# A change to a kernel

A Trainium2 kernel in raw Bass. Each change is traced through the code before it is run; then its result is given, and at the end why.

## The inputs

The reference program's inputs, by name, type and shape:

~~~text
L0_attn_x: float32 [2, 2048, 512]
L0_attn_Wq: float32 [512, 2048]
L0_attn_Wk: float32 [512, 2048]
L0_attn_Wv: float32 [512, 2048]
L0_attn_Wa: float32 [512, 16]
L0_attn_ba: float32 [16]
L0_attn_Wb: float32 [512, 16]
L0_attn_bb: float32 [16]
L0_attn_Wg: float32 [512, 2048]
L0_attn_Wo: float32 [2048, 512]
L0_attn_qcw: float32 [2048, 4]
L0_attn_qcb: float32 [2048]
L0_attn_kcw: float32 [2048, 4]
L0_attn_kcb: float32 [2048]
L0_attn_vcw: float32 [2048, 4]
L0_attn_vcb: float32 [2048]
L0_attn_ln_w: float32 [128]
L0_attn_ln_b: float32 [128]
L0_ffn_topk_idx: int32 [2, 256, 4]
L0_ffn_topk_weight: float32 [2, 256, 4]
L0_ffn_gate_weight: float32 [16, 352, 512]
L0_ffn_up_weight: float32 [16, 352, 512]
L0_ffn_down_weight: float32 [16, 512, 352]
~~~

## The kernel

This version passes the check below. Parts that the changes do not touch are left out, as marked.

~~~python
from contextlib import ExitStack
import concourse.bass as bass
import concourse.mybir as mybir
F32 = mybir.dt.float32
F32R = mybir.dt.float32r
I32 = mybir.dt.int32
ALU = mybir.AluOpType
ACT = mybir.ActivationFunctionType
P = 128
B, T, HID = 2, 2048, 512
H, D = 16, 128
KS = 4
NT = B * T
KC = HID // P
C = 128
G = 4
GT = G * C
GROUPS = T // GT
NG = NT // GT
NH = B * H
E, I, TOPK = 16, 352, 4
# ... lines 22 to 24 left out
SB = 16
TB = 32
NB = P // SB
STEPS = 38
UNROLL = 3
CHAIN = {1: 0, 6: 1, 8: 2, 11: 3, 15: 4, 18: 5, 19: 6, 22: 7, 23: 8, 26: 9, 30: 10, 36: 11}
PIECES = [len(range(-(-48 * i // STEPS), -(-48 * (i + 1) // STEPS))) for i in range(STEPS)]
PJ_OF = [[0, 1, 2, 0], [1, 2, 0, 1], [2, 0, 1, 2], [0, 1, 2, 1]]
# ... lines 33 to 43 left out
PLACE_AT = {30: (0, 1), 7: (2, 3)}
TN_PLACE_AT = 6
# ... lines 46 to 51 stand in the diff
def wait(eng, sem, value):
    if isinstance(value, int) and value <= 0:
        return
    eng.wait_ge(sem, value)
def fixed(eng, value, most):
    return value if isinstance(value, int) else eng.snap(eng.to_reg(value), max_val=most)
def loop(eng, n, turn):
    turn(0)
    with eng.Fori(1, n) as i:
        turn(i)
def program(nc, x, Wq, Wk, Wv, Wab, bab, Wg, Wo, taps, ln_w, ln_b, topk_idx, topk_weight, gate_up, down, out):
# ... lines 63 to 70 stand in the diff
        scale_d = nc.dram_tensor("scale_d", (NG, H, GT), F32, kind="Internal").ap()
        oT_d = nc.dram_tensor("oT_d", (NH, P, T), F32, kind="Internal").ap()
        base_d = nc.dram_tensor("base_d", (P // SB, 2, SB, G * SB), F32, kind="Internal").ap()
        x_rows = x.rearrange("b t n -> (b t) n")
        out_rows = out.rearrange("b t n -> (b t) n")
        ident = sb("ident", [P, 2, P])
        pow_half = sb("pow_half", [P, G])
        moe = sb("moe", [P, GT // P, HID])
        bank = [ctx.enter_context(nc.psum_tensor(f"bank{i}", [P, 512], F32)) for i in range(8)]
        x0 = (sb("x0_hi", [P, KC, GT], F32R), sb("x0_lo", [P, KC, GT], F32R))
# ... lines 81 to 92 stand in the diff
    TT = GT // P
    with ExitStack() as ctx:
        def sb(name, shape, dt=F32):
            return ctx.enter_context(nc.sbuf_tensor(name, shape, dt))
        def sem(name):
            return ctx.enter_context(nc.semaphore(name))
        x_hi, x_lo = x0
        w_hi, w_lo = w_cut
# ... lines 101 to 133 left out
        x_loaded = sem("x_loaded")
# ... lines 135 to 138 left out
        xn_done = sem("xn_done")
# ... lines 140 to 163 left out
        h_done = sem("h_done")
        h_hi_done = sem("h_hi_done")
# ... lines 166 to 171 stand in the diff
        END = E // 2 - 1
        def parts(g):
            return (x_hi, x_lo) if isinstance(g, int) and g == 0 else (xT_hi, xT_lo)
        block = ctx.enter_context(nc.Block())
        @block.sync
        def _(sp):
            def load_x(g):
                sp.dma_start(x_in[:], x_rows[bass.ds(g * GT, GT), :].rearrange("(i p) n -> p i n", p=P))\
                  .then_inc(x_loaded, 16)
            def load_expert(i):
                e = fixed(sp, i & (E - 1), E - 1)
                wait(sp, gu_lo_done, i)
                sp.dma_start(gu_raw[:], gate_up[bass.ds(e, 1)].rearrange("o (k p) n -> p (o k) n", p=P))\
                  .then_inc(gu_loaded, 16)
                wait(sp, dn_lo_done, i)
                sp.dma_start(dn_raw[:, 0:2], down[bass.ds(e, 1), 0:2 * P].rearrange("o (k p) n -> p (o k) n", p=P))\
                  .then_inc(dn_loaded, 16)
                sp.dma_start(dn_raw[0:I - 2 * P, 2], down[bass.ds(e, 1), 2 * P:I].rearrange("o p n -> (o p) n"))\
                  .then_inc(dn_loaded, 16)
            def store(g):
                hi, lo = parts(g)
                wait(sp, hi_done, g * TT + TT)
                sp.dma_start(xT_hi_d[bass.ds(g, 1)].rearrange("o p k t -> (o p) k t"), hi[:].bitcast(F32))\
                  .then_inc(xT_stored, 16)
                wait(sp, ab_done, g + 1)
                wait(sp, lo_done, g * TT + TT)
                sp.dma_start(xT_lo_d[bass.ds(g, 1)].rearrange("o p k t -> (o p) k t"), lo[:].bitcast(F32))\
                  .then_inc(xT_stored, 16)
                for part, dst in enumerate(gates_d[0:2]):
                    sp.dma_start(dst[bass.ds(g, 1)].rearrange("o h t -> (o h) t"), ab[part * H:(part + 1) * H, :])\
                      .then_inc(ab_stored, 16)
                wait(sp, gam_done, (g + 1) * G)
                sp.dma_start(gates_d[2][bass.ds(g, 1)].rearrange("o h t -> (o h) t"), gam[:].rearrange("h c t -> h (c t)"))\
                  .then_inc(ab_stored, 16)
# ... lines 206 to 211 stand in the diff
            wait(sp, dn_cleared, 1)
            load_expert(0)
# ... lines 214 to 224 stand in the diff
                load_expert(2 * j + 2)
                store(j)
            wait(sp, xn_done, END * TT)
            load_expert(2 * END + 1)
            load_x(END)
# ... lines 230 to 235 stand in the diff
            pool.memset(ident[:], 0.0).then_inc(const_built, 1)
            pool.memset(pow_half[:], -0.5).then_inc(const_built, 1)
            wait(pool, const_built, 2)
            for c in range(2):
                pool.affine_select(out=ident[:, c], in_=ident[:, c], compare_op=ALU.not_equal, fill=1.0, base=0,
# ... lines 241 to 243 left out
            def cut_low(e, q):
                wait(pool, dn_hi_done, e + 1)
                pool.tensor_tensor(dn_lo[:, q], dn_raw[:], dn_hi[:, q].bitcast(F32), ALU.subtract)\
                    .then_inc(dn_lo_done, 1)
            def deviation(g):
                wait(pool, veps_done, 2 * g + 2)
                pool.tensor_tensor(rstd[:], veps[:], pow_half[:], ALU.pow).then_inc(rstd_done, 1)
            def low(g, tiles):
                hi, lo = parts(g)
                for i in tiles:
# ... lines 254 to 257 left out
                    pool.tensor_tensor(lo[:, :, cols], xT[:, :, cols], hi[:, :, cols].bitcast(F32),
                                       ALU.subtract).then_inc(lo_done, 1)
# ... lines 260 to 266 stand in the diff
                        n = IC[m][1]
# ... lines 268 to 273 stand in the diff
                        cut_low(e + 1, 1 - q)
                    if group and q == 0:
# ... lines 276 to 283 stand in the diff
                pool.tensor_tensor(w_lo[:, i], w_raw[:, i], w_hi[:, i].bitcast(F32), ALU.subtract).then_inc(w_lo_done, 1)
            turn(END, final=True)
        @block.vector
        def _(dve):
            def statistics(g):
                last = TT - 1
                for i in range(TT):
                    if i == 0:
                        wait(dve, x_loaded, g * 16 + 16)
# ... lines 293 to 335 left out
            def cut_low(e, q):
                wait(dve, gu_hi_done, e + 1)
                dve.tensor_tensor(gu_lo[:, q], gu_raw[:], gu_hi[:, q].bitcast(F32), ALU.subtract)\
                   .then_inc(gu_lo_done, 1)
            cut_low(0, 0)
            gammas(0)
            def turn(j, group=True, final=False):
                for q in range(2):
                    e = 2 * j + q
                    for m in range(NM):
                        n = IC[m][1]
                        wait(dve, gated_done, NM * e + m + 1)
                        wait(dve, h_lo_done, NM * e)
                        dve.tensor_tensor(h[0:n, m], gated[0:n, m % 2], bank[2 * (m % 2) + 1][0:n, :], ALU.mult)\
                           .then_inc(h_done, 1)
                    if not (final and q == 1):
                        cut_low(e + 1, 1 - q)
                    if group and q == 0:
                        statistics(j)
                    if final and q == 1:
                        gammas(j)
                    for t in range(TT):
                        wait(dve, down_done, TT * e + t + 1)
                        wait(dve, moe_done, TT * e + 1)
                        dve.scalar_tensor_tensor(out=moe[:, t], in0=DOWN[t][:], scalar=route[:, t, bass.ds(e, 1)],
                                                 in1=moe[:, t], op0=ALU.mult, op1=ALU.add).then_inc(moe_done, 1)
                    if group and q == 0:
                        normalise(j)
                    if group and q == 1 and not final:
                        gammas(j)
# ... lines 366 to 370 left out
        def _(act):
            def cut_high(e, q):
                wait(act, gu_loaded, 16 * e + 16)
                act.activation(gu_hi[:, q], gu_raw[:], ACT.Copy).then_inc(gu_hi_done, 1)
                wait(act, dn_loaded, 32 * e + 32)
                act.activation(dn_hi[:, q], dn_raw[:], ACT.Copy).then_inc(dn_hi_done, 1)
            def take(g, tiles):
                for i in tiles:
# ... lines 379 to 386 left out
                    act.activation(parts(g)[0][:, :, cols], tile, ACT.Copy).then_inc(hi_done, 1)
            def gates(g):
                wait(act, z_done, g + 1)
                wait(act, ab_stored, g * 64)
                act.activation(ab[:], PREP[0][0:2 * H, :], ACT.Sigmoid, bias=bab_s[:, 0:1]).then_inc(ab_done, 1)
            take(0, range(TT))
# ... lines 393 to 399 stand in the diff
                        n = IC[m][1]
                        wait(act, gu_done, NM * e + m + 1)
                        wait(act, h_done, NM * e + max(m - 1, 0))
                        act.activation(gated[0:n, m % 2], bank[2 * (m % 2)][0:n, :], ACT.Silu).then_inc(gated_done, 1)
# ... lines 404 to 417 stand in the diff
                act.activation(w_hi[:, i], w_raw[:, i], ACT.Copy).then_inc(w_hi_done, 1)
            turn(END, final=True)
        @block.tensor
        def _(pe):
            def turn_tiles(g, tiles):
                for i in tiles:
                    wait(pe, xn_done, g * TT + i + 1)
# ... lines 425 to 440 left out
            def turn(j, group=True, final=False):
                for q in range(2):
# ... lines 443 to 445 left out
                    for m in range(NM):
# ... lines 447 to 450 left out
                        for u in range(2):
                            dst = bank[2 * (m % 2) + u][0:n, :]
# ... lines 453 to 466 left out
                    for m in range(NM):
# ... lines 468 to 472 left out
                        for t in range(TT):
                            dst, rows = DOWN[t][:], slice(t * P, (t + 1) * P)
# ... lines 475 to 480 left out
                    if group and q == 1 and not final:
                        gates(j)
            turn(0, group=False)
# ... lines 484 to 490 stand in the diff
        def sb(name, shape, dt=F32):
            return ctx.enter_context(nc.sbuf_tensor(name, shape, dt))
        def sem(name):
            return ctx.enter_context(nc.semaphore(name))
# ... lines 495 to 497 left out
        sel = sb("sel", [P, G, SB])
# ... lines 499 to 506 stand in the diff
        conv = [sb(f"conv{i}", [P, GT + KS - 1]) for i in range(3)]
# ... lines 508 to 530 left out
        TT = sb("TT", [P, 3, G, C])
# ... lines 532 to 534 left out
        S = sb("S", [P, D])
# ... lines 536 to 542 left out
        on = sb("on", [P, G, D])
        oT = sb("oT", [P, GT])
        oG = sb("oG", [P, GT])
        PJ, WL, WH, TR, CO = bank[0:3], bank[3], bank[4], bank[5], bank[6:8]
# ... lines 547 to 549 left out
        x_loaded = [sem(f"hx_loaded{g}") for g in range(GROUPS)]
        w_loaded = [sem(f"w_loaded{i}") for i in range(NPROJ)]
        tap_loaded = sem("tap_loaded")
        alpha_loaded = [sem(f"alpha_loaded{i}") for i in range(2)]
        beta_loaded = [sem(f"beta_loaded{i}") for i in range(2)]
# ... lines 555 to 560 stand in the diff
        mid_done = sem("mid_done")
# ... lines 562 to 568 left out
        silu_done = sem("silu_done")
        tanh_done = sem("tanh_done")
# ... lines 571 to 584 left out
        whi_done = sem("whi_done")
        wlo_done = sem("wlo_done")
# ... lines 587 to 598 left out
        conv_done = sem("conv_done")
# ... lines 600 to 613 left out
        def turns(eng, turn):
# ... lines 615 to 617 left out
            turn(eng, -1, 3, 11, False, True, True, True, True, False)
            for g in range(GROUPS):
                turn(eng, 0, g, g, True, True, True, True, True, g > 0)
            with nc.Fori(1, NH - 1, UNROLL, engines=bass.OrderedEngineSet([eng.engine]), hint_back_edge=True) as h3:
                for j in range(UNROLL):
# ... lines 623 to 630 stand in the diff
            return at
# ... lines 632 to 637 left out
        def cut_head(hh, g):
# ... lines 639 to 645 stand in the diff
        def _(sp):
            def load_x(b, g):
                group = b * GROUPS + g
                sp.dma_start(x_hi[g][:].bitcast(F32), xT_hi_d[group]).then_inc(x_loaded[g], 16)
                sp.dma_start(x_lo[g][:].bitcast(F32), xT_lo_d[group]).then_inc(x_loaded[g], 16)
            def load_w(i, h):
                sp.dma_start(w_raw[:, i], weights[i][:, bass.ds(h * D, D)].rearrange("(k p) n -> p k n", p=P))\
                  .then_inc(w_loaded[i], 16)
# ... lines 654 to 675 left out
            def spread(hh, g, d):
                at = counter(hh, g)
                for half in range(2):
                    if half == 0:
                        sp.wait_ge(lc_done, at(1, d + 1))
                    sp.dma_start(base_d[:, half], Lc[:].rearrange("p c t -> p (c t)")).then_inc(base_stored, 16)
                sp.wait_ge(base_stored, at(32, d + 1))
# ... lines 683 to 689 stand in the diff
                if not (isinstance(hh, int) and after[0] >= NH):
                    wait(sp, s_done, at(4, 0, 1))
                    load_gamma(*after)
# ... lines 693 to 700 stand in the diff
                    sp.wait_ge(decay_done, at(1, 5))
# ... lines 702 to 708 stand in the diff
                        sp.wait_ge(wlo_done, hh * NPROJ + (i + 1))
# ... lines 710 to 715 stand in the diff
                    sp.dma_start(oT_d[bass.ds(where, 1), :, gw * GT:(gw + 1) * GT].rearrange("o p t -> (o p) t"), oG[:])\
                      .then_inc(o_stored, 16)
# ... lines 718 to 721 left out
            sp.dma_start(lnw[:], ln_w).then_inc(ln_loaded, 16)
            sp.dma_start(lnb[:], ln_b).then_inc(ln_loaded, 16)
# ... lines 724 to 745 left out
            for g in range(GROUPS):
                turn(H - 2, g, x_next={1: 0, 2: 1, 3: 2}.get(g))
            for g in range(GROUPS):
                turn(H - 1, g, x_next={0: 3}.get(g))
            batch[0] = 1
            with sp.Fori(H, NH - 2) as hh:
# ... lines 752 to 762 stand in the diff
            n = 0
# ... lines 764 to 766 left out
            pool.memset(oT[:, 0:P], 0.0).then_inc(built, 1)
            pool.memset(q_gamma[:, 0, 0:1], 0.0).then_inc(x_loaded[0], 32)
# ... lines 769 to 771 left out
            part = oT[:, 0:P].rearrange("p (q r) -> p q r", r=TB)[:, :, 0:SB]
            pool.memset(part, 1.0).then_inc(built, 1)
            n += 1
            blocks = same[:].rearrange("p (q r) -> p q r", r=SB)
# ... lines 776 to 789 left out
            def cut_low(i, value):
# ... lines 791 to 797 stand in the diff
                    if s in SOLVE_AT and (proj if s > STEPS // 2 else inv):
# ... lines 799 to 837 left out
                    if ln and s == OG_AT:
                        pool.wait_ge(oT_done, at(1, 0))
                        wait(pool, o_stored, at(16, -1))
                        pool.wait_ge(gate_done, at(1, 0))
                        pool.tensor_tensor(oG[:], oT[:], gT[:, (n - 1) % 6], ALU.mult).then_inc(oG_done, 1)
# ... lines 843 to 848 stand in the diff
            dve.memset(S[:], 0.0).then_inc(s_done, 1)
            for c in range(G):
                dve.tensor_reduce(sel[:, c], ident[:, 0].rearrange("p (q i) -> p i q", i=SB), mybir.AxisListType.X,
                                  ALU.add).then_inc(sel_built, 1)
# ... lines 853 to 855 left out
            dve.tensor_reduce(same_c[:], same[:].rearrange("p (q t) -> p t q", t=TB), mybir.AxisListType.X, ALU.add)\
               .then_inc(compact_built, 1)
# ... lines 858 to 864 stand in the diff
                    if late and s == AT_AT:
# ... lines 866 to 870 left out
                    if g == 0 and s == 0 and proj and not (isinstance(hh, int) and hh < 0):
# ... lines 872 to 877 stand in the diff
                        for c in range(G):
                            dve.bn_stats(stats[:, c], o[:, (g - 1) % 2, c]).then_inc(stats_done, 1)
                    if ln and s == K_AT:
                        dve.wait_ge(stats_done, at(4, 0))
                    if late and s == K_AT:
# ... lines 883 to 966 left out
        def _(act):
            def cut_high(i, loads):
                act.wait_ge(w_loaded[i], loads)
# ... lines 970 to 976 stand in the diff
                w32 = WH[:, GT // 2:GT // 2 + GT // 8].rearrange("p (c t) -> p c t", c=G // 2)
                for s in range(STEPS):
                    if s == VSILU_AT and inv:
                        act.wait_ge(conv_done, at(9, 4))
                        wait(act, v_turned, at(1, 1))
                        act.activation(vT[:, n % 3], conv[2][:, 0:GT], ACT.Silu, bias=tap[:, 2, KS:KS + 1])\
                           .then_inc(silu_done, 1)
                        act.wait_ge(proj_done, at(NPROJ, 4))
# ... lines 985 to 1070 left out
                    if proj and s == QSILU_AT:
# ... lines 1072 to 1074 left out
                        act.activation(qT[:, (n + 4) % 3], conv[1][:, 0:GT], ACT.Silu, bias=tap[:, 1, KS:KS + 1])\
                           .then_inc(silu_done, 1)
                    if ln and s == OT_AT:
                        act.wait_ge(o_turned, at(1, 0))
                        wait(act, oG_done, at(1, -1))
                        act.activation(oT[:], TR[:], ACT.Identity, bias=lnb[:, 0:1], scale=lnw[:, 0:1])\
                           .then_inc(oT_done, 1)
                    if (g, s) in CUT_AT and cut_head(hh, g) is not None:
                        i = CUT_AT[g, s]
# ... lines 1084 to 1093 stand in the diff
                def bank_waits(i):
                    back, user = PJ_FREED[g][i]
                    if user == 3:
                        wait(pe, tanh_done, at(1, 5 - back))
                    else:
                        wait(pe, conv_done, at(9, 4 - back, 3 * user + 3))
                def project_some(pieces):
                    for _ in range(pieces):
                        i, j = divmod(sent[0], 3 * KC)
                        k, part = divmod(j, 3)
                        sent[0] += 1
                        dst = PJ[PJ_OF[g][i]][:]
                        if j == 0:
                            bank_waits(i)
                            if i == 0 and not (isinstance(hh, int) and hh < 0 and g == 0):
                                pe.wait_ge(x_loaded[g], (((hh + 1) >> 4) + 1) * 32)
                            if not (isinstance(hh, int) and hh < 0):
# ... lines 1111 to 1116 stand in the diff
                    if v == 0 and inv:
                        pe.wait_ge(tn_done, at(2, 3, 1))
                        if late:
                            pe.wait_ge(at_done, at(1, 2))
                    if v == 0 and mid:
# ... lines 1122 to 1170 left out
                def chain_step(k):
                    c, r = divmod(k, 3)
                    w = CO[c % 2]
                    first, final = g == 0 and c == 0, g == 3 and c == 3
# ... lines 1175 to 1204 left out
                for s in range(STEPS):
                    if late and s == A_AT:
                        pe.wait_ge(silu_done, at(3, 1, 2))
# ... lines 1208 to 1212 left out
                        last.then_inc(a_done, 1)
                    if s in VISIT_AT:
# ... lines 1215 to 1224 stand in the diff
                        if inv:
                            pe.wait_ge(lt_done, at(1, 4))
                        wait(pe, oT_done, at(1, -1))
                        for c in range(G - 1 if g == 2 else G):
                            last = pe.transpose(TR[:, chunk(c)], kT[:, (n + 1) % 6, chunk(c)], ident[:, 0])
                        last.then_inc(k_turned, 1)
                    if late and s == VT_AT:
                        pe.wait_ge(silu_done, at(3, 2))
# ... lines 1233 to 1246 left out
                    if ln and s == ON_TURN_AT:
# ... lines 1248 to 1250 left out
                        elif late:
                            pe.wait_ge(v_done, at(1, 2))
                        wait(pe, oT_done, at(1, -1))
                        for c in range(G):
# ... lines 1255 to 1278 stand in the diff
        o_lo_done = sem("o_lo_done")
        tile_done = sem("tile_done")
        x_moe_done = sem("x_moe_done")
# ... lines 1282 to 1333 stand in the diff
        @block.vector
        def _(dve):
# ... lines 1336 to 1342 stand in the diff
                if isinstance(j, int) and j < MOE_PAIRS:
                    dve.tensor_tensor(x_t[:, q], x_t[:, q], moe[:, 2 * j + q], ALU.add).then_inc(x_moe_done, 1)
                    wait(dve, x_moe_done, 2 * j + q + 1)
                wait(dve, tile_done, 2 * j + q + 1)
                wait(dve, y_stored[q], 16 * j)
                dve.tensor_tensor(y[:, q], bank[q][:], x_t[:, q], ALU.add).then_inc(y_done, 1)
            def turn(j, last=False):
                cut(j, 1)
                finish(j, 0)
                if not last:
# ... lines 1353 to 1362 stand in the diff
                turn(j)
            turn(PAIRS - 1, last=True)
        @block.tensor
        def _(pe):
            def turn(j):
                for q in range(2):
                    wait(pe, o_hi_done, 2 * j + q + 1)
# ... lines 1370 to 1380 stand in the diff
    import numpy as np
    import concourse.bacc as bacc
    from concourse import mybir as _mybir
    from concourse.bass_utils import run_bass_kernel_spmd
    a = {n.removeprefix("L0_"): np.asarray(v) for n, v in inputs.items()}
# ... lines 1386 to 1408 left out
~~~

## The check

Each version is built for the chip and then run in the instruction-level simulator with its race detector on. The run must end, and the outputs must be finite and agree with the reference within bounds. A version can fail by a data race, a semaphore race, a deadlock, NaN or inf, wrong values, a read of memory that it has not written, or a refusal by the build. The simulator fills memory that was never written with NaN and refuses most reads of bytes that still belong to an earlier tile.

## Change 1, to the kernel above

~~~diff
--- before.py
+++ after.py
@@ -46,6 +46,9 @@
 MT32_AT, TT64_AT, MT64_AT, TT128_AT = 21, 4, 27, 6
 O_AT = {16: 0, 28: 1, 29: 2, 1: 3}
 TAP_AT = {14: 0, 17: 1, 28: 2}
+TILES, TILE0 = 4, 4
+TILE_CUT_AT = {20: (0, 1), 26: (1, 1), 33: (2, 1), 4: (3, 0)}
+TILE_AT = 2
 CUT_AT = {(3, 20): 0, (3, 23): 1, (3, 36): 2, (0, 18): 3}
 SOLVE_PER = 2 * (SB - 1)
 BUILT = 12
@@ -63,8 +66,8 @@
     with ExitStack() as ctx:
         def sb(name, shape, dt=F32):
             return ctx.enter_context(nc.sbuf_tensor(name, shape, dt))
-        xT_hi_d = nc.dram_tensor("xT_hi_d", (NG, P, KC, GT), F32, kind="Internal").ap()
-        xT_lo_d = nc.dram_tensor("xT_lo_d", (NG, P, KC, GT), F32, kind="Internal").ap()
+        xT_hi_d = nc.dram_tensor("xT_hi_d", (NG + GROUPS, P, KC, GT), F32, kind="Internal").ap()
+        xT_lo_d = nc.dram_tensor("xT_lo_d", (NG + GROUPS, P, KC, GT), F32, kind="Internal").ap()
         alpha_d = nc.dram_tensor("alpha_d", (NG, H, GT), F32, kind="Internal").ap()
         beta_d = nc.dram_tensor("beta_d", (NG, H, GT), F32, kind="Internal").ap()
         gamma_d = nc.dram_tensor("gamma_d", (NG, H, G * (1 + C)), F32, kind="Internal").ap()
@@ -81,12 +84,16 @@
         w_raw = sb("w_raw", [P, 4, KC, D])
         w_cut = (sb("w_hi", [P, 4, KC, D], F32R), sb("w_lo", [P, 4, KC, D], F32R))
         weights = (Wk, Wq, Wv, Wg)
-        inputs = (x_rows, Wab, bab, topk_idx, topk_weight, gate_up, down)
+        wo_rows = Wo.rearrange("(r k p) n -> r p k n", p=P, k=KC)
+        inputs = (x_rows, wo_rows, Wab, bab, topk_idx, topk_weight, gate_up, down)
         prepare(nc, bank, ident, pow_half, moe, x0, w_raw, w_cut, weights, inputs, (xT_hi_d, xT_lo_d), (alpha_d, beta_d, gamma_d, scale_d))
-        heads(nc, bank, ident, pow_half, xT_hi_d, xT_lo_d, (alpha_d, beta_d, gamma_d, scale_d), base_d, oT_d, x0, w_raw, w_cut, weights, taps, ln_w, ln_b)
-        project(nc, bank, moe, x_rows, oT_d, Wo, out_rows)
+        x_hi = [x0[0]] + [sb(f"hx_hi{g}", [P, KC, GT], F32R) for g in range(1, GROUPS)]
+        x_lo = [x0[1]] + [sb(f"hx_lo{g}", [P, KC, GT], F32R) for g in range(1, GROUPS)]
+        heads(nc, bank, ident, pow_half, xT_hi_d, xT_lo_d, (alpha_d, beta_d, gamma_d, scale_d), base_d, oT_d, x_hi, x_lo, w_raw, w_cut, weights, taps, ln_w, ln_b,
+              x_rows, out_rows)
+        project(nc, bank, moe, x_rows, oT_d, x_hi, x_lo, w_raw, w_cut, out_rows)
 def prepare(nc, bank, ident, pow_half, moe, x0, w_raw, w_cut, weights, inputs, xT_d, gates_d):
-    x_rows, Wab, bab, topk_idx, topk_weight, gate_up, down = inputs
+    x_rows, wo_rows, Wab, bab, topk_idx, topk_weight, gate_up, down = inputs
     xT_hi_d, xT_lo_d = xT_d
     DOWN, PREP = (bank[4], bank[5], bank[2], bank[3]), bank[6:8]
     NM = len(IC)
@@ -166,6 +173,10 @@
         h_lo_done = sem("h_lo_done")
         down_done = sem("down_done")
         moe_done = sem("moe_done")
+        wo_loaded = sem("wo_loaded")
+        wo_hi_done = sem("wo_hi_done")
+        wo_lo_done = sem("wo_lo_done")
+        wo_stored = sem("wo_stored")
         w_loaded = sem("pw_loaded")
         w_hi_done = sem("pw_hi_done")
         w_lo_done = sem("pw_lo_done")
@@ -206,6 +217,13 @@
                 wait(sp, scale_done, g + 1)
                 sp.dma_start(gates_d[3][bass.ds(g, 1)].rearrange("o h t -> (o h) t"), scale[:].rearrange("h c t -> h (c t)"))\
                   .then_inc(ab_stored, 16)
+            def load_wo(r):
+                wait(sp, wo_lo_done, 4 * r)
+                sp.dma_start(w_raw[:].rearrange("p k c d -> p k (c d)"), wo_rows[r]).then_inc(wo_loaded, 16)
+            def store_wo(r):
+                for part, done, dst in ((w_hi, wo_hi_done, xT_hi_d), (w_lo, wo_lo_done, xT_lo_d)):
+                    wait(sp, done, 4 * r + 4)
+                    sp.dma_start(dst[NG + r], part[:].bitcast(F32).rearrange("p k c d -> p k (c d)")).then_inc(wo_stored, 16)
             load_x(0)
             sp.dma_start(wab[:], Wab.rearrange("(k p) n -> p k n", p=P)).then_inc(small_loaded, 16)
             sp.dma_start(bab_s[:], bab).then_inc(small_loaded, 16)
@@ -214,11 +232,24 @@
             sp.dma_start(idx[:], topk_idx.rearrange("(t p) k -> p t k", p=P)).then_inc(top_loaded, 16)
             sp.dma_start(top_w[:], topk_weight.rearrange("(t p) k -> p t k", p=P)).then_inc(top_loaded, 16)
             store(0)
+            load_wo(0)
             load_expert(1)
             load_expert(2)
+            store_wo(0)
+            load_wo(1)
+            wait(sp, xn_done, TT)
+            load_expert(3)
+            load_x(1)
+            store_wo(1)
+            load_wo(2)
+            load_expert(4)
+            store_wo(2)
+            load_wo(3)
+            store(1)
+            store_wo(3)
             for i in range(4):
                 sp.dma_start(w_raw[:, i], weights[i][:, 0:D].rearrange("(k p) n -> p k n", p=P)).then_inc(w_loaded, 16)
-            with sp.Fori(1, END) as j:
+            with sp.Fori(2, END) as j:
                 wait(sp, xn_done, j * TT)
                 load_expert(2 * j + 1)
                 load_x(j)
@@ -230,6 +261,7 @@
             store(END)
             wait(sp, xT_stored, NG * 32)
             wait(sp, ab_stored, NG * 64)
+            wait(sp, wo_stored, GROUPS * 32)
         @block.gpsimd
         def _(pool):
             pool.memset(dn_raw[:, 2], 0.0).then_inc(dn_cleared, 1)
@@ -260,7 +292,13 @@
             deviation(0)
             low(0, range(TT))
             cut_low(0, 0)
-            def turn(j, group=True, final=False):
+            def wo_low(r, blocks):
+                for i in blocks:
+                    wait(pool, wo_stored, 32 * r)
+                    wait(pool, wo_hi_done, 4 * r + i + 1)
+                    pool.tensor_tensor(w_lo[:, i], w_raw[:, i], w_hi[:, i].bitcast(F32), ALU.subtract)\
+                        .then_inc(wo_lo_done, 1)
+            def turn(j, group=True, final=False, wo=False):
                 for q in range(2):
                     e = 2 * j + q
                     for m in range(NM):
@@ -268,6 +306,8 @@
                         wait(pool, h_hi_done, NM * e + m + 1)
                         pool.tensor_tensor(h_lo[0:n, m], h[0:n, m], h_hi[0:n, m].bitcast(F32), ALU.subtract)\
                             .then_inc(h_lo_done, 1)
+                        if wo:
+                            wo_low(e, ((0,), (1,), (2, 3))[m])
                         if final and q == 1 and m < 2:
                             low(j, (2 * m, 2 * m + 1))
                     if not (final and q == 1):
@@ -276,8 +316,9 @@
                         deviation(j)
                     if group and q == 1 and not final:
                         low(j, range(TT))
-            turn(0, group=False)
-            with pool.Fori(1, END) as j:
+            turn(0, group=False, wo=True)
+            turn(1, wo=True)
+            with pool.Fori(2, END) as j:
                 turn(j)
             wait(pool, w_hi_done, 4)
             for i in range(4):
@@ -393,7 +434,12 @@
             cut_high(0, 0)
             wait(act, small_loaded, 32)
             gates(0)
-            def turn(j, group=True, final=False):
+            def wo_high(r, blocks):
+                for i in blocks:
+                    wait(act, wo_stored, 32 * r)
+                    wait(act, wo_loaded, 16 * r + 16)
+                    act.activation(w_hi[:, i], w_raw[:, i], ACT.Copy).then_inc(wo_hi_done, 1)
+            def turn(j, group=True, final=False, wo=False):
                 for q in range(2):
                     e = 2 * j + q
                     for m in range(NM):
@@ -404,14 +450,17 @@
                         wait(act, h_done, NM * e + m + 1)
                         wait(act, down_done, TT * e)
                         act.activation(h_hi[0:n, m], h[0:n, m], ACT.Copy).then_inc(h_hi_done, 1)
+                        if wo:
+                            wo_high(e, ((0,), (1,), (2, 3))[m])
                         if group and q == 1 and m < 2:
                             take(j, (2 * m, 2 * m + 1))
                     if not (final and q == 1):
                         cut_high(e + 1, 1 - q)
                     if group and q == 1:
                         gates(j)
-            turn(0, group=False)
-            with act.Fori(1, END) as j:
+            turn(0, group=False, wo=True)
+            turn(1, wo=True)
+            with act.Fori(2, END) as j:
                 turn(j)
             wait(act, w_loaded, 64)
             for i in range(4):
@@ -484,7 +533,8 @@
             with pe.Fori(1, END) as j:
                 turn(j)
             turn(END, final=True)
-def heads(nc, bank, ident, pow_half, xT_hi_d, xT_lo_d, gates_d, base_d, oT_d, x0, w_raw, w_cut, weights, taps, ln_w, ln_b):
+def heads(nc, bank, ident, pow_half, xT_hi_d, xT_lo_d, gates_d, base_d, oT_d, x_hi, x_lo, w_raw, w_cut, weights, taps, ln_w, ln_b,
+          x_rows, out_rows):
     NPROJ = len(weights)
     alpha_d, beta_d, gamma_d, scale_d = gates_d
     with ExitStack() as ctx:
@@ -499,8 +549,6 @@
         none = sb("none", [P, KS - 1])
         lnw = sb("lnw", [P, 1])
         lnb = sb("lnb", [P, 1])
-        x_hi = [x0[0]] + [sb(f"hx_hi{g}", [P, KC, GT], F32R) for g in range(1, GROUPS)]
-        x_lo = [x0[1]] + [sb(f"hx_lo{g}", [P, KC, GT], F32R) for g in range(1, GROUPS)]
         w_hi, w_lo = w_cut
         tap_next = sb("tap_next", [P, 3, KS + 1])
         tap = sb("tap", [P, 3, KS + 1])
@@ -555,6 +603,10 @@
         gamma_loaded = [sem(f"gamma_loaded{i}") for i in range(2)]
         scale_loaded = [sem(f"scale_loaded{i}") for i in range(2)]
         o_stored = sem("o_stored")
+        xt_loaded = sem("xt_loaded")
+        y_done = sem("hy_done")
+        y_stored = sem("hy_stored")
+        quarter_loaded = sem("quarter_loaded")
         proj_done = sem("proj_done")
         a_done = sem("a_done")
         step_done = sem("step_done")
@@ -623,8 +675,8 @@
                     for g in range(GROUPS):
                         turn(eng, h3 + j, g, (4 + 4 * j + g) % 12, True, True, True, True, True, True)
             for g in range(GROUPS):
-                turn(eng, NH - 1, g, 4 + g, True, g < 3, g < 2, g < 1, False, True)
-            turn(eng, NH, 0, 8, False, False, False, False, False, True)
+                turn(eng, NH - 1, g, 4 + g, True, g < 3, g < 2, g < 1, False, True, tile=g)
+            turn(eng, NH, 0, 8, False, False, False, False, False, True, tile=TILES)
         def counter(hh, g):
             def at(per, d, c=0):
                 return hh * (GROUPS * per) + ((g + d) * per + c)
@@ -639,7 +691,7 @@
             ahead = hh + (2 if g == 3 else 1)
             if not isinstance(ahead, int):
                 return ahead
-            return ahead if 1 <= ahead < NH else None
+            return ahead if 1 <= ahead <= NH else None
         def row_loads(hh, g):
             return (hh * (GROUPS // 2)) * 16 + (g // 2 + 1) * 16
         @block.sync
@@ -683,7 +735,22 @@
                 row = SB * G * SB
                 sp.dma_start(Lb[:].rearrange("p i c t -> p (i c t)"),
                              bass.AP(base_d.tensor, 0, [[row, P // 8], [0, 8], [1, row]])).then_inc(base_loaded, 16)
-            def turn(hh, g, x_next=None, after_next=True):
+            oT = oT_d.rearrange("(b h) p t -> b p h t", b=B)
+            def load_quarter(i, j, done):
+                sp.dma_start(w_raw[:, i], oT[0, :, KC * i:KC * i + KC, j * P:(j + 1) * P]).then_inc(done, 16)
+            def load_tile(j):
+                for i in range(NPROJ):
+                    sp.wait_ge(wlo_done, (NH + j - 2) * NPROJ + i + 1)
+                    if j < TILES:
+                        load_quarter(i, TILE0 + j, w_loaded[i])
+                    else:
+                        load_quarter(i, 0, quarter_loaded)
+            def load_xt(j):
+                sp.dma_start(conv[j % 3][:, 0:GT], x_rows[(TILE0 + j) * P:(TILE0 + j + 1) * P, :]).then_inc(xt_loaded, 16)
+            def store_y(j):
+                sp.wait_ge(y_done, j + 1)
+                sp.dma_start(out_rows[(TILE0 + j) * P:(TILE0 + j + 1) * P, :], conv[j % 3][:, 0:GT]).then_inc(y_stored, 16)
+            def turn(hh, g, x_next=None, b_next=1, after_next=True, tile=None):
                 at = counter(hh, g)
                 after = (hh, g + 1) if g < 3 else (hh + 1, 0)
                 later = (hh + 1, g + 2) if g < 2 else (hh + 2, g - 2)
@@ -693,8 +760,8 @@
                     wait(sp, r_done, at(4, 0))
                     load_scale(*after)
                 if x_next is not None:
-                    sp.wait_ge(proj_done, NPROJ * ((H - 1) * GROUPS + x_next + 1))
-                    load_x(1, x_next)
+                    sp.wait_ge(proj_done, NPROJ * ((b_next * H - 1) * GROUPS + x_next + 1))
+                    load_x(b_next, x_next)
                 if not (isinstance(hh, int) and later[0] >= NH):
                     sp.wait_ge(diag_b_done, at(1, 5))
                     load_beta(*later)
@@ -702,7 +769,10 @@
                     load_alpha(*later)
                 if not (isinstance(hh, int) and hh == NH - 1):
                     spread(hh, g, 4)
-                if g == 1 and after_next:
+                if isinstance(hh, int) and hh == NH - 2 and g == 1:
+                    sp.wait_ge(o_stored, 16 * H * GROUPS)
+                    load_tile(0)
+                elif g == 1 and after_next:
                     h2 = (hh + 2) & (H - 1)
                     h2 = fixed(sp, h2, H - 1)
                     for i in range(NPROJ):
@@ -710,6 +780,17 @@
                         load_w(i, h2)
                     sp.wait_ge(tap_copied, hh + 2)
                     load_tap(h2)
+                if tile is not None:
+                    if tile == 0:
+                        sp.wait_ge(silu_done, NH * GROUPS * 3)
+                        for j in range(3):
+                            load_xt(j)
+                    else:
+                        store_y(tile - 1)
+                    load_tile(tile + 1)
+                    if tile == 2:
+                        sp.wait_ge(y_stored, 16)
+                        load_xt(3)
                 if not (isinstance(hh, int) and hh == 0 and g == 0):
                     sp.wait_ge(oG_done, at(1, 0))
                     where, gw = (hh, g - 1) if g > 0 else (hh - 1, 3)
@@ -752,11 +833,14 @@
                 for g in range(GROUPS):
                     turn(hh, g)
             for g in range(GROUPS):
-                turn(NH - 2, g)
+                turn(NH - 2, g, x_next={1: 0, 2: 1, 3: 2}.get(g), b_next=2)
             for g in range(GROUPS):
-                turn(NH - 1, g, after_next=False)
+                turn(NH - 1, g, x_next={0: 3}.get(g), b_next=2, after_next=False, tile=g)
+            store_y(TILES - 1)
             sp.wait_ge(oG_done, NH * GROUPS)
             sp.dma_start(oT_d[NH - 1, :, 3 * GT:4 * GT], oG[:]).then_inc(o_stored, 16)
+            sp.wait_ge(quarter_loaded, 16 * NPROJ)
+            sp.wait_ge(y_stored, 16 * TILES)
             sp.wait_ge(o_stored, 16 * NH * GROUPS)
         @block.gpsimd
         def _(pool):
@@ -791,7 +875,7 @@
                 pool.wait_ge(whi_done, value)
                 pool.tensor_tensor(w_lo[:, i], w_raw[:, i], w_hi[:, i].bitcast(F32), ALU.subtract).then_inc(wlo_done, 1)
             pool.wait_ge(compact_built, 2)
-            def turn(pool, hh, g, n, chain, late, mid, inv, proj, ln):
+            def turn(pool, hh, g, n, chain, late, mid, inv, proj, ln, tile=None):
                 at = counter(hh, g)
                 par, cur = (g + 1) % 2, g % 2
                 for s in range(STEPS):
@@ -843,6 +927,10 @@
                     if (g, s) in CUT_AT and cut_head(hh, g) is not None:
                         i = CUT_AT[g, s]
                         cut_low(i, (cut_head(hh, g) - 1) * NPROJ + (i + 1))
+                    if tile is not None and s in TILE_CUT_AT:
+                        i, j = TILE_CUT_AT[s][0], tile + TILE_CUT_AT[s][1]
+                        if 0 < j < TILES:
+                            cut_low(i, (NH + j - 1) * NPROJ + (i + 1))
             turns(pool, turn)
         @block.vector
         def _(dve):
@@ -858,7 +946,7 @@
             dve.tensor_reduce(mask_c[:], oT[:, 0:P].rearrange("p (q t) -> p t q", t=TB), mybir.AxisListType.X, ALU.add)\
                .then_inc(compact_built, 1)
             dve.wait_ge(compact_built, 2)
-            def turn(dve, hh, g, n, chain, late, mid, inv, proj, ln):
+            def turn(dve, hh, g, n, chain, late, mid, inv, proj, ln, tile=None):
                 at = counter(hh, g)
                 par, cur = (g + 1) % 2, g % 2
                 for s in range(STEPS):
@@ -872,6 +960,11 @@
                         dve.wait_ge(tap_loaded, (hh + 2) * 16)
                         dve.wait_ge(silu_done, at(3, 4))
                         dve.tensor_copy(tap[:], tap_next[:]).then_inc(tap_copied, 1)
+                    if tile and s == TILE_AT:
+                        dve.wait_ge(proj_done, (NH * GROUPS + tile) * NPROJ)
+                        dve.wait_ge(xt_loaded, 16 * (3 if tile < 4 else 4))
+                        y = conv[(tile - 1) % 3][:, 0:GT]
+                        dve.tensor_tensor(y, PJ[(tile - 1) % 3][:], y, ALU.add).then_inc(y_done, 1)
                     if ln and s == BN_AT:
                         dve.wait_ge(o_copied, at(4, 0))
                         wait(dve, on_done, at(4, -1))
@@ -970,7 +1063,7 @@
                 act.activation(w_hi[:, i], w_raw[:, i], ACT.Copy).then_inc(whi_done, 1)
             act.wait_ge(built, BUILT)
             act.wait_ge(ln_loaded, 32)
-            def turn(act, hh, g, n, chain, late, mid, inv, proj, ln):
+            def turn(act, hh, g, n, chain, late, mid, inv, proj, ln, tile=None):
                 at = counter(hh, g)
                 par, cur = (g + 1) % 2, g % 2
                 w64 = WH[:, 0:GT // 4].rearrange("p (c t) -> p c t", c=G // 2)
@@ -1084,10 +1177,15 @@
                         h = cut_head(hh, g)
                         act.wait_ge(proj_done, (h - 1) * (GROUPS * NPROJ) + (3 * NPROJ + i + 1))
                         cut_high(i, h * 16)
+                    if tile is not None and s in TILE_CUT_AT:
+                        i, j = TILE_CUT_AT[s][0], tile + TILE_CUT_AT[s][1]
+                        if 0 < j < TILES:
+                            act.wait_ge(proj_done, (NH * GROUPS + j - 1) * NPROJ + i + 1)
+                            cut_high(i, (NH + j) * 16)
             turns(act, turn)
         @block.tensor
         def _(pe):
-            def turn(pe, hh, g, n, chain, late, mid, inv, proj, ln):
+            def turn(pe, hh, g, n, chain, late, mid, inv, proj, ln, tile=None):
                 at = counter(hh, g)
                 par, cur = (g + 1) % 2, g % 2
                 sent = [0]
@@ -1111,6 +1209,24 @@
                                 pe.wait_ge(wlo_done, hh * NPROJ + (i + 1))
                         a, b = ((w_hi, x_hi[g]), (w_hi, x_lo[g]), (w_lo, x_hi[g]))[part]
                         last = pe.matmul(dst, a[:, i, k], b[:, k], start=(j == 0), stop=(j == 3 * KC - 1))
+                        if j == 3 * KC - 1:
+                            last.then_inc(proj_done, 1)
+                def out_some(pieces):
+                    for _ in range(pieces):
+                        i, j = divmod(sent[0], 3 * KC)
+                        k, part = divmod(j, 3)
+                        sent[0] += 1
+                        if j == 0:
+                            if i == 0:
+                                wait(pe, y_done, tile - 2)
+                                pe.wait_ge(conv_done, (NH * GROUPS - 1) * 9 + (9 if tile else 3))
+                                if tile:
+                                    pe.wait_ge(tanh_done, NH * GROUPS)
+                            pe.wait_ge(x_loaded[i], (B + 1) * 32)
+                            pe.wait_ge(wlo_done, (NH + tile - 1) * NPROJ + (i + 1))
+                        a, b = ((w_hi, x_hi[i]), (w_hi, x_lo[i]), (w_lo, x_hi[i]))[part]
+                        last = pe.matmul(PJ[tile % 3][:], a[:, i, k], b[:, k], start=(i == 0 and j == 0),
+                                         stop=(i == NPROJ - 1 and j == 3 * KC - 1))
                         if j == 3 * KC - 1:
                             last.then_inc(proj_done, 1)
                 def visit_waits(v):
@@ -1215,10 +1331,14 @@
                         visit_waits(VISIT_AT[s])
                     if proj:
                         project_some(1)
+                    if tile is not None and tile < TILES:
+                        out_some(1)
                     if s in VISIT_AT:
                         visit(VISIT_AT[s])
                     if proj:
                         project_some(PIECES[s] - 1)
+                    if tile is not None and tile < TILES:
+                        out_some(PIECES[s] - 1)
                     if chain and s in CHAIN:
                         chain_step(CHAIN[s])
                     if late and s == KT_AT:
@@ -1255,24 +1375,20 @@
                             last = pe.transpose(TR[:, chunk(c)], on[:, c], ident[:, 0])
                         last.then_inc(o_turned, 1)
             turns(pe, turn)
-def project(nc, bank, moe, x_rows, oT_d, Wo, out_rows):
-    HQ = 4
+def project(nc, bank, moe, x_rows, oT_d, wo_hi, wo_lo, w_raw, w_cut, out_rows):
+    DONE = TILES // 2
     with ExitStack() as ctx:
         def sb(name, shape, dt=F32):
             return ctx.enter_context(nc.sbuf_tensor(name, shape, dt))
         def sem(name):
             return ctx.enter_context(nc.semaphore(name))
-        wo_raw = sb("wo_raw", [P, H, HID])
-        wo_hi = sb("wo_hi", [P, H, HID], F32R)
-        wo_lo = sb("wo_lo", [P, H, HID], F32R)
-        o_raw = sb("o_raw", [P, 2, H, P])
-        o_hi = sb("o_hi", [P, 2, H, P], F32R)
-        o_lo = sb("o_lo", [P, 2, H, P], F32R)
+        def tile_of_heads(tile):
+            return tile[:].rearrange("p i k d -> p (i k) d")
+        o_raw = [tile_of_heads(w_raw), sb("o_raw", [P, H, P])[:]]
+        o_hi = [tile_of_heads(w_cut[0]), sb("o_hi", [P, H, P], F32R)[:]]
+        o_lo = [tile_of_heads(w_cut[1]), sb("o_lo", [P, H, P], F32R)[:]]
         x_t = sb("x_t", [P, 2, HID])
         y = sb("y", [P, 2, HID])
-        wo_loaded = [sem(f"wo_loaded{k}") for k in range(H // HQ)]
-        wo_hi_done = sem("wo_hi_done")
-        wo_lo_done = sem("wo_lo_done")
         o_loaded = [sem(f"o_loaded{q}") for q in range(2)]
         x_loaded = [sem(f"xr_loaded{q}") for q in range(2)]
         o_hi_done = sem("o_hi_done")
@@ -1282,52 +1398,47 @@
         y_done = sem("y_done")
         y_stored = [sem(f"y_stored{q}") for q in range(2)]
         oT = oT_d.rearrange("(b h) p t -> b p h t", b=B)
-        PAIRS = NT // P // 2
+        PAIRS = NT // P // 2 - DONE
         MOE_PAIRS = GT // P // 2
         block = ctx.enter_context(nc.Block())
         @block.sync
         def _(sp):
             def load_o(b, i, q):
-                sp.dma_start(o_raw[:, q], oT[bass.ds(b, 1), :, :, bass.ds(i * (2 * P) + q * P, P)]
+                sp.dma_start(o_raw[q], oT[bass.ds(b, 1), :, :, bass.ds(i * (2 * P) + q * P, P)]
                              .rearrange("o p h t -> (o p) h t")).then_inc(o_loaded[q], 16)
-            load_o(0, 0, 0)
-            wo_rows = Wo.rearrange("(h p) n -> p h n", p=P)
-            for k in range(H // HQ):
-                sp.dma_start(wo_raw[:, k * HQ:(k + 1) * HQ], wo_rows[:, k * HQ:(k + 1) * HQ]).then_inc(wo_loaded[k], 16)
-            def turn(b, i, begun=False):
-                j = b * (PAIRS // B) + i
+            def turn(j, b, i, begun=False):
                 for q in range(2):
                     if not (begun and q == 0):
                         wait(sp, o_lo_done, 2 * j + q - 1)
                         load_o(b, i, q)
                     wait(sp, y_done, 2 * j + q - 1)
-                    sp.dma_start(x_t[:, q], x_rows[bass.ds(j * (2 * P) + q * P, P), :]).then_inc(x_loaded[q], 16)
-            turn(0, 0, begun=True)
-            with sp.Fori(1, PAIRS // B) as i:
-                turn(0, i)
-            with sp.Fori(0, PAIRS // B) as i:
-                turn(1, i)
+                    sp.dma_start(x_t[:, q], x_rows[bass.ds(b * T + i * (2 * P) + q * P, P), :]).then_inc(x_loaded[q], 16)
+            turn(0, 0, 0, begun=True)
+            turn(1, 0, 1)
+            with sp.Fori(MOE_PAIRS, T // P // 2 - DONE) as j:
+                turn(j, 0, j + DONE)
+            with sp.Fori(T // P // 2 - DONE, PAIRS) as j:
+                turn(j, 1, j - (T // P // 2 - DONE))
         @block.gpsimd
         def _(pool):
-            def turn(j):
+            def turn(j, i):
                 for q in range(2):
                     wait(pool, y_done, 2 * j + q + 1)
-                    pool.dma_start(out_rows[bass.ds(j * (2 * P) + q * P, P), :], y[:, q]).then_inc(y_stored[q], 16)
-            loop(pool, PAIRS, turn)
+                    pool.dma_start(out_rows[bass.ds(i * (2 * P) + q * P, P), :], y[:, q]).then_inc(y_stored[q], 16)
+            for j in range(MOE_PAIRS):
+                turn(j, j)
+            with pool.Fori(MOE_PAIRS, PAIRS) as j:
+                turn(j, j + DONE)
             for q in range(2):
                 wait(pool, y_stored[q], 16 * PAIRS)
         @block.scalar
         def _(act):
-            wait(act, o_loaded[0], 16)
-            act.activation(o_hi[:, 0], o_raw[:, 0], ACT.Copy).then_inc(o_hi_done, 1)
-            for i in range(0, H, HQ):
-                act.wait_ge(wo_loaded[i // HQ], 16)
-                act.activation(wo_hi[:, i:i + HQ], wo_raw[:, i:i + HQ], ACT.Copy).then_inc(wo_hi_done, 1)
+            act.activation(o_hi[0], o_raw[0], ACT.Copy).then_inc(o_hi_done, 1)
             def turn(j, skip=0):
                 for q in range(skip, 2):
-                    wait(act, o_loaded[q], 16 * j + 16)
+                    wait(act, o_loaded[q], 16 * j + 16 * q)
                     wait(act, tile_done, 2 * j + q - 1)
-                    act.activation(o_hi[:, q], o_raw[:, q], ACT.Copy).then_inc(o_hi_done, 1)
+                    act.activation(o_hi[q], o_raw[q], ACT.Copy).then_inc(o_hi_done, 1)
             turn(0, skip=1)
             with act.Fori(1, PAIRS) as j:
                 turn(j)
@@ -1336,7 +1447,7 @@
             def cut(j, q):
                 wait(dve, o_hi_done, 2 * j + q + 1)
                 wait(dve, tile_done, 2 * j + q - 1)
-                dve.tensor_tensor(o_lo[:, q], o_raw[:, q], o_hi[:, q].bitcast(F32), ALU.subtract)\
+                dve.tensor_tensor(o_lo[q], o_raw[q], o_hi[q].bitcast(F32), ALU.subtract)\
                    .then_inc(o_lo_done, 1)
             def finish(j, q):
                 wait(dve, x_loaded[q], 16 * j + 16)
@@ -1353,10 +1464,6 @@
                     cut(j + 1, 0)
                 finish(j, 1)
             cut(0, 0)
-            for i in range(0, H, HQ):
-                wait(dve, wo_hi_done, i // HQ + 1)
-                dve.tensor_tensor(wo_lo[:, i:i + HQ], wo_raw[:, i:i + HQ], wo_hi[:, i:i + HQ].bitcast(F32),
-                                  ALU.subtract).then_inc(wo_lo_done, 1)
             for j in range(MOE_PAIRS):
                 turn(j)
             with dve.Fori(MOE_PAIRS, PAIRS - 1) as j:
@@ -1370,11 +1477,10 @@
                     wait(pe, o_lo_done, 2 * j + q + 1)
                     wait(pe, y_done, 2 * j + q - 1)
                     for i in range(H):
-                        if isinstance(j, int) and j == 0 and q == 0 and i % HQ == 0:
-                            pe.wait_ge(wo_lo_done, i // HQ + 1)
-                        pe.matmul(bank[q][:], o_hi[:, q, i], wo_hi[:, i], start=(i == 0), stop=False)
-                        pe.matmul(bank[q][:], o_hi[:, q, i], wo_lo[:, i], start=False, stop=False)
-                        last = pe.matmul(bank[q][:], o_lo[:, q, i], wo_hi[:, i], start=False, stop=(i == H - 1))
+                        r, k = divmod(i, KC)
+                        pe.matmul(bank[q][:], o_hi[q][:, i], wo_hi[r][:, k], start=(i == 0), stop=False)
+                        pe.matmul(bank[q][:], o_hi[q][:, i], wo_lo[r][:, k], start=False, stop=False)
+                        last = pe.matmul(bank[q][:], o_lo[q][:, i], wo_hi[r][:, k], start=False, stop=(i == H - 1))
                     last.then_inc(tile_done, 1)
             loop(pe, PAIRS, turn)
 def kernel(**inputs):
~~~

### Trace

1. Hunks in order.
 - Constants: `TILES, TILE0 = 4, 4`, `TILE_CUT_AT`, `TILE_AT`.
 - `program`: `xT_hi_d`/`xT_lo_d` grow to NG+GROUPS = 12 slots; `x_hi`/`x_lo` move to the outer stack.
 - `prepare`: Wo goes through `w_raw`, `w_hi`, `w_lo` into slots 8..11, with four `wo_*` semaphores.
 - `heads`: signature; `xt_loaded`, `hy_done`, `hy_stored`, `quarter_loaded`; the last turns take `tile`; `cut_head` admits NH.
 - `heads`, SP: `load_tile`, `load_xt`, `store_y`, a third `load_x`. Pool/ACT cut the tiles, DVE adds x, PE runs `out_some` into `PJ`.
 - `project`: Wo loads and cuts go; slot 0 uses `w_raw`/`w_cut`; PAIRS = 14 and the indices shift.

2. Shapes. `wo_rows[r]` is [p, k, n] with row r*512+k*128+p, so it is head 4r+k. `w_raw` viewed `p k (c d)` is [128, 4, 512], and `dst[NG + r]` has the same shape. `load_quarter` takes oT[0, :, 4i:4i+4, 128 tokens], shape [128, 4, 128], into `w_raw[:, i]`. The matmul of `w_hi[:, i, k]` with `x_hi[i][:, k]` pairs head 4i+k with its own Wo rows and gives [128, 512], one bank. One start and one stop cover the 48 pieces. The shapes agree.

3. Does the Wo pipeline in `prepare` order its own rounds? `load_wo(r)` waits `wo_lo_done` 4r. `wo_high` waits `wo_stored` 32r and `wo_loaded` 16r+16. `wo_low` waits `wo_hi_done` 4r+i+1. Round 1: both stores of round 0 (32) precede the rewrite of `w_hi`, and the lo store waited for `wo_lo_done` 4, so Pool has finished reading. Round 3 waits 96. No store of round r can be issued before round r is cut, so these counts do not mix. Experts 0..3 use turns 0 and 1, e = 2j+q = 0..3, which matches the peeled turns on ACT and Pool. On SP, experts 1..4 and x group 1 are issued across those rounds, which removes the j = 1 trip; `Fori(2, END)` agrees.

4. After round 3, who protects `w_hi`? The last store is `store_wo(3)`; then SP loads `w_raw[:, i]` for head 0, and ACT waits only `w_loaded` 64 before writing `w_hi`. No `wo_stored` 128 stands on ACT. Both DMAs are on SP's queue with 128 partitions outermost, so both use 16 engines. The Trainium skill's DMA page says that within one queue of one engine, when a later descriptor completes an earlier one has finished reading, though not writing. The hazard here is a read of `w_hi` against a later write, and the full 64 implies those reads are over. For `w_lo` the argument is the same. It closes on the hardware rule, but no semaphore states it, so a detector keeping semaphore order alone could object.

5. Third load of x. In turn 30, x_next g is loaded after `proj_done` 4*(124+g+1); head 31 group g is projected in turn (30, g), which yields exactly that number. `load_x(2, 3)` waits 512. `x_loaded[g]` reaches 96, and `out_some` waits (B+1)*32 = 96. Group 0 of batch 0 is counted by the memset's 32. Ordered.

6. Tile weights. `load_tile(0)` at (30, 1) waits `wlo_done` 120+i+1, the low cut of head 31. That load is the 32nd, so `w_loaded` is 512 = h*16 at h = 32. The cuts of (30, 3) and (31, 0) wait `proj_done` 508+i+1. Tile 1: ACT waits 512+i+1 and w_loaded 33*16; the low cut gives 128+i+1, which PE's tile 1 wait names. The steps 20, 26 and 33 of tile 0 and step 4 of the next turn cover i = 0..3. The quarter into `w_raw` at tile 3 waits 136+i+1, the tile 3 cut. All agree.

7. Banks. Turn (30, 3) uses banks 0, 1, 2, 1. Tile 0 waits conv_done 127*9+3, tile 1 adds 1152 and tanh 128, tile 2 uses bank 2 under 1152, tile 3 reuses bank 0 after `y_done` 1. Tile t is added in turn t+1 at step 2, with `proj_done` 512+4(t+1). No open bank remains.

8. `conv` as x buffer. `load_xt(0..2)` wait `silu_done` 384, the final reader count; the last V silu is in turn (31, 0), where `inv` holds. DVE waits 48 for tiles 0..2 and 64 for tile 3. SP's load of `x_hi[3]` stands ahead of the silu wait, so PE is not blocked by it; no cycle shows.

9. `y_stored` by hand. SP turn (31, 1): `store_y(0)` waits y_done 1 and issues a DMA out of `conv[0]`, +16. Turn (31, 2): `store_y(tile - 1)` is `store_y(1)`, waits y_done 2 and issues a DMA out of `conv[1]`, +16 on the same semaphore. After `load_tile(3)` comes `sp.wait_ge(y_stored, 16)` and `load_xt(3)`, which writes `conv[0]`.
 Is `store_y(0)` known complete before `store_y(1)` is issued? SP waits on `y_stored` nowhere between them. `y_done` 2 comes from DVE, which waits `proj_done` and `xt_loaded` 48, neither fed by the store. PE's tiles 1 and 2 skip the `y_done` wait. So both stores may be in flight with up to 32 increments outstanding, and the value 16 can be met by a mixture.

10. What the Trainium skill says of that: its DMA page gives each of 16 engines a +1 per DMA and warns that with two DMAs in flight on one semaphore a wait for the first can pass through the second's early completions. Eight engines done with both stores give 16 while eight have not finished reading `conv[0]`. The wait then fails to order `load_xt(3)` after the read. This is an ambiguous wait, with a conflicting write behind it.

11. `project`. PAIRS 14: j = 0, 1 are pairs 0, 1; j = 2..5 are pairs 4..7; j = 6..13 are batch 1, i = 0..7, and the output index j+2 gives 8..15. ACT's `16 * j + 16 * q` fits, since slot 0's first tile was brought by `quarter_loaded` (waited 64 at the end of `heads`). The waits on Wo cuts go with the cuts themselves, and `x_hi` holds Wo.

12. Weighing. Step 4 rests on queue read order that the Trainium skill grants; step 9 has nothing behind it and matches the skill's own warning. Arithmetic, shapes and space raise nothing else. The forecast is that the detector rejects the wait on `y_stored` at 16, which increments of two unordered stores can meet; a data race reported on `w_hi` is the nearest alternative.

Verdict before the run: it fails with a semaphore race (chance of passing: 25 in 100).

### Result

The version passed the check. It also gave the right result on a Trainium2 chip.

## Why change 1 passed

A near version failed with a data race:

~~~text
RaceCondition: Single-core race (core 0)
WRITE(w_raw) without proper synchronization with prior op READ(w_raw) which is Pool instruction #4873, but this WRITE is only synchronized with Pool instructions through #4871. The current op is SDMA packets on HWDGE queue of SP (qSPDynamicHW) engines 0,1,2,3,4,5,6,7,8,9,10,11,12,13,14,15 (#1329 on engine 0).
Prior Instruction I-5584 :  PL TensorTensor wait:S[whi_done]>=128 out=[dt.float32r@w_lo_set+1536:[[2048, 128], [1, 512]]] in=[dt.float32@w_raw_set+1536:[[2048, 128], [1, 512]], dt.float32@w_hi_set+1536:[[2048, 128], [1, 512]]] op=AluOpType.subtract  update:S[wlo_done]++1
[cut]
~~~

From that version to this one:

~~~diff
--- before.py
+++ after.py
@@ -48,5 +48,5 @@
 TAP_AT = {14: 0, 17: 1, 28: 2}
 TILES, TILE0 = 4, 4
-TILE_CUT_AT = {12: (0, 1), 22: (1, 1), 31: (2, 1), 4: (3, 0)}
+TILE_CUT_AT = {20: (0, 1), 26: (1, 1), 33: (2, 1), 4: (3, 0)}
 TILE_AT = 2
 CUT_AT = {(3, 20): 0, (3, 23): 1, (3, 36): 2, (0, 18): 3}
~~~

The place most easily broken is the shared counter `wlo_done`: it names a block only by its position in Pool's order of cuts.

In turn (31, 0) two lists of cuts meet. `CUT_AT` has `(0, 18): 3`, the last block of tile 0, run as `cut_low(3, 128)`. `TILE_CUT_AT` starts tile 1 with `20: (0, 1)`, run as `cut_low(0, 129)`. Step 18 precedes step 20, so `wlo_done` 128 means block 3 was read. SP's `load_tile(1)` waits (32+1-2)*4+3+1 = 128 before it rewrites `w_raw[:, 3]`.

The near version had `12: (0, 1)`. Pool then cut tile 1's block 0 first, and that cut raised `wlo_done` to 128 while block 3 was still to be read. The message fits: the prior read is a Pool subtract with `wait:S[whi_done]>=128` at `w_raw_set+1536`, which is block 3 (3*512), and the SP DMA is synchronised with Pool only through #4871, not #4873. The printed part names `w_raw` as written but not the block. By the code, the first DMA into block 3 after the load that this cut reads is `load_tile(1)` at i = 3.

The later turns keep the order too: in (31, 1) step 4 cuts tile 1's block 3 (132), then step 20 cuts tile 2's block 0 (133). This follows from the code and the message.

The trace in hindsight. Steps 9 and 10 went wrong: "SP waits on `y_stored` nowhere between them" was taken to leave `store_y(0)` open at the wait for 16. `load_tile(3)` stands before that wait, and it needs `wlo_done` 133 to 136, the cuts of tile 2. Those need `w_loaded` at 34*16, raised by `load_tile(2)`, which SP issued after `store_y(0)` on the same queue. Both transfers have 128 partitions outermost, so 16 engines each. By the Trainium skill's DMA page a load's increment lands only after every earlier write of its engine, so all 16 increments of `store_y(0)` have landed, and its reads of `conv[0]` are over. Step 12 repeats the error when it says that step 9 "has nothing behind it". Whether the detector reasons this way is not printed; it passed the version.

Step 6 checked that steps 20, 26, 33 and 4 "cover i = 0..3" but never set step 20 against `(0, 18): 3` on the shared counter, which was the real risk.

To carry over. When a second list of steps adds increments to a counter whose values stand for particular blocks, merge both lists in the engine's program order and check that each value is still reached by the block it stands for. Before calling a wait ambiguous, follow the waits the same queue passes just before it.
